# A change to a kernel

A Trainium2 kernel in raw Bass. Each change is traced through the code before it is run; then its result is given, and at the end why.

## The inputs

The reference program's inputs, by name, type and shape:

~~~text
L0_attn_a_x: float32 [8, 512, 128]
L0_attn_a_time_mix_k: float32 [1, 1, 128]
L0_attn_a_time_mix_v: float32 [1, 1, 128]
L0_attn_a_time_mix_r: float32 [1, 1, 128]
L0_attn_a_time_decay: float32 [128]
L0_attn_a_time_first: float32 [128]
L0_attn_a_Wk: float32 [128, 128]
L0_attn_a_Wv: float32 [128, 128]
L0_attn_a_Wr: float32 [128, 128]
L0_attn_a_Wo: float32 [128, 128]
L0_attn_b_Wq: float32 [128, 128]
L0_attn_b_Wk: float32 [128, 128]
L0_attn_b_Wv: float32 [128, 128]
L0_ffn_W1: float32 [8, 128, 512]
L0_ffn_b1: float32 [8, 512]
L0_ffn_W2: float32 [8, 512, 128]
L0_ffn_b2: float32 [8, 128]
L0_ffn_Wr: float32 [128, 8]
L0_ffn_br: float32 [8]
L1_attn_a_wqk: float32 [128, 128]
L1_attn_a_bqk: float32 [128]
L1_attn_a_gamma: float32 [2, 128]
L1_attn_a_beta: float32 [2, 128]
L1_attn_a_wv: float32 [128, 128]
L1_attn_a_bv: float32 [128]
L1_attn_a_rel_bias: float32 [32]
L1_attn_b_in_proj_w: float32 [512, 128]
L1_attn_b_conv_w: float32 [256, 1, 4]
L1_attn_b_conv_b: float32 [256]
L1_attn_b_x_proj_w: float32 [40, 256]
L1_attn_b_dt_proj_w: float32 [256, 8]
L1_attn_b_dt_proj_b: float32 [256]
L1_attn_b_A_log: float32 [256, 16]
L1_attn_b_D: float32 [256]
L1_attn_b_out_proj_w: float32 [128, 256]
L1_ffn_gate: float32 [128, 8]
L1_ffn_W1: float32 [8, 128, 256]
L1_ffn_b1: float32 [8, 256]
L1_ffn_W2: float32 [8, 256, 128]
L1_ffn_b2: float32 [8, 128]
~~~

## The kernel

This version passes the check below. Parts that the changes do not touch are left out, as marked.

~~~python
from contextlib import ExitStack
import math
import concourse.bass as bass
from concourse import mybir
F32 = mybir.dt.float32
F32R = mybir.dt.float32r
ALU = mybir.AluOpType
ACT = mybir.ActivationFunctionType
AX_X = mybir.AxisListType.X
P = 128
BATCHES = 8
S = 512
# ... lines 13 to 17 left out
def count(b, per, n):
    loop, constant = b
    return loop * (2 * per) + (constant * per + n)
# ... lines 21 to 52 left out
        for half in range(2):
            body((loop, half))
def rounds(eng, body, roles=3):
    def straight(r):
        body(*[(0, r - n) if 0 <= r - n < BATCHES else None for n in range(roles)])
    before = roles - 1 + (BATCHES - roles + 1) % 2
    for r in range(before):
        straight(r)
    with eng.Fori(0, (BATCHES - before) // 2) as loop:
        for half in range(2):
            body(*[(loop, before + half - n) for n in range(roles)])
    for r in range(BATCHES, BATCHES + roles - 1):
        straight(r)
# ... lines 66 to 77 left out
    even, odd, mv, half = m.bn[:, h, :, 0:3], m.bn[:, h, :, 3:6], m.mean_var[:, h], m.half_stats
# ... lines 79 to 85 left out
def normalise(pool, nc, m, s, b, stage):
    h = b[1] % 2
    mv, rstd = m.mean_var[:, h], m.rstd[:, h]
    pool.wait_ge(s.stats, count(b, 1, 8 * stage + 1))
    pool.tensor_tensor(rstd, mv[:, :, 1], m.minus_half[:, :], ALU.pow).then_inc(s.rstd, 1)
    pool.wait_ge(s.transposed, count(b, 1, 8 * stage + 1))
    wide = [P, TILES, P]
    pool.tensor_tensor(by_tile(m.xn[:, h, :]), by_tile(m.x[:, rows(b)]), mv[:, :, 0:1].to_broadcast(wide),
                       ALU.subtract).then_inc(s.centred, 1)
    pool.wait_ge(s.rstd, count(b, 1, 8 * stage + 1))
    pool.wait_ge(s.centred, count(b, 1, 8 * stage + 1))
    pool.tensor_tensor(by_tile(m.xn[:, h, :]), by_tile(m.xn[:, h, :]), rstd.unsqueeze(2).to_broadcast(wide),
                       ALU.mult).then_inc(s.normed, 1)
# ... lines 99 to 110 left out
def experts_tensor(pe, nc, m, s, f, stage):
# ... lines 112 to 154 left out
    def body(new, now):
        v = after(new, BATCHES * f.use) if new else None
        if not now:
            transpose_batch(pe, nc, m, s, new, stage)
            logits(new, v)
            return
        u = after(now, BATCHES * f.use)
        for e in range(E):
            if e == AHEAD and new:
                transpose_batch(pe, nc, m, s, new, stage)
            first_layer(now, u, e)
            if e:
                second_layer(now, u, e - 1)
            if e == AHEAD and new:
                logits(new, v)
        second_layer(now, u, E - 1)
        pe.wait_ge(f.gates_made, count(u, 1, 1))
        if new:
            pe.wait_ge(f.shifted, count(v, 1, 1))
        second_biases(now, u)
    rounds(pe, body, 2)
def experts_scalar(act, nc, m, s, f, stage):
# ... lines 177 to 188 left out
    def body(new, now):
        v = after(new, BATCHES * f.use) if new else None
        if not now:
            keep(new)
            exponentials(v)
            return
        u = after(now, BATCHES * f.use)
        for e in range(E):
            if e == AHEAD and new:
                keep(new)
            act.wait_ge(f.out, count(u, outs, e + 2 if e >= 2 else e + 1))
            for j in range(NB):
                n = e * NB + j
                act.wait_ge(f.first, count(u, E * NB, n + 1))
                act.activation(f.hid[:, e % 2, j, :], m.bank[2 + n % 4][:, :], f.func,
                               bias=f.b1[:, n:n + 1]).then_inc(f.hidden, 1)
        if new:
            exponentials(v)
        act.wait_ge(f.gates_turned, count(u, 1, 1))
        act.activation(m.gates_t[0:E, :], m.bank[1][0:E, :], ACT.Copy).then_inc(f.gates_kept, 1)
    rounds(act, body, 2)
def experts_pool(pool, nc, m, s, f, stage):
    normalise(pool, nc, m, s, (0, 1), stage)
    with pool.Fori(0, BATCHES // 2 - 1) as loop:
        for n in range(2, 4):
            normalise(pool, nc, m, s, (loop, n), stage)
def experts_vector(dve, nc, m, s, f, stage):
# ... lines 216 to 220 left out
    ahead = Steps(dve, f.ahead_steps, 3)
# ... lines 222 to 269 left out
    def body(new, now):
        if new:
            v = after(new, BATCHES * f.use)
            ahead.begin(v)
        if not now:
            take_statistics(dve, nc, m, s, after(new, 1), stage, ahead)
            route(new, v)
            return
        u = after(now, BATCHES * f.use)
        dve.wait_ge(f.gates_made, count(u, 1, 1))
        for e in range(outs):
            if new and e == 1:
                take_statistics(dve, nc, m, s, after(new, 1), stage, ahead)
            if new and e == AHEAD + 1:
                route(new, v)
            dve.wait_ge(f.out, count(u, outs, e + 4))
            dve.wait_ge(f.added, count(u, outs, e + 2))
            out = m.bank[6 + (now[1] * outs + e) % 2]
            if e < E:
                for t in range(TILES):
                    last = dve.scalar_tensor_tensor(m.x[:, rows(now, t, 1)], out[:, t * P:(t + 1) * P],
                                                    f.gates[:, now[1] % 2, t, e:e + 1], m.x[:, rows(now, t, 1)], ALU.mult, ALU.add)
            else:
                last = dve.tensor_tensor(m.x[:, rows(now)], out[:, :], m.x[:, rows(now)], ALU.add)
            last.then_inc(f.added, 1)
# ... lines 295 to 299 left out
    rounds(dve, body, 2)
def rwkv_tensor(pe, nc, m, s, f, stage):
    pe.wait_ge(f.weights_mixed, 6)
    def body(new, now, late, done):
        if new:
            h = new[1] % 2
            after_it, before = m.xt[:, h, 1:S + 1], m.xt[:, h, 0:S]
            transpose_batch(pe, nc, m, s, new, stage)
            xt_ready(pe, s, new, stage)
            if new[1]:
                pe.wait_ge(f.k_kept, count(new, 1, 0))
            if late:
                pe.wait_ge(f.vr_kept, count(late, 2, 2))
            for n, bank in enumerate((2, 3 + h, 5 + h)):
                pe.matmul(m.bank[bank][:, :], f.w_now[:, n, :], after_it, start=True, stop=False)
                pe.matmul(m.bank[bank][:, :], f.w_before[:, n, :], before, start=False, stop=True).then_inc(f.kvr, 1)
        if late:
            pe.wait_ge(f.mixed, count(late, 1, 1))
            pe.wait_ge(f.added, count(late, 1, 1))
            for t in range(TILES):
                last = pe.matmul(m.bank[1][:, t * P:(t + 1) * P], f.rw[:, t * P:(t + 1) * P], f.wo[:, :], start=True, stop=True)
            last.then_inc(f.out, 1)
    rounds(pe, body, 4)
def rwkv_scalar(act, nc, m, s, f, stage):
    act.wait_ge(f.decayed, 1)
    def body(new, now, late, done):
        if new:
            keep_transposed(act, nc, m, s, new, stage)
        if now:
            h = now[1] % 2
            if done:
                act.wait_ge(f.mixed, count(done, 1, 1))
            act.wait_ge(f.kvr, count(now, 3, 3))
            act.activation(f.vr[:, h, 0, :], m.bank[3 + h][:, :], ACT.Copy).then_inc(f.vr_kept, 1)
            act.activation(f.vr[:, h, 1, :], m.bank[5 + h][:, :], ACT.Tanh, scale=0.5).then_inc(f.vr_kept, 1)
        if late:
            act.wait_ge(f.below, count(late, 1, 1))
            act.activation(f.log[:, :], f.den[:, :], ACT.Ln).then_inc(f.logs, 1)
            act.wait_ge(f.logs, count(late, 1, 1))
            act.activation(f.inverse[:, :], f.log[:, :], ACT.Exp, scale=-1.0).then_inc(f.inverses, 1)
        if now:
            act.wait_ge(f.less, count(now, 2, 2))
            act.wait_ge(f.less_pool, count(now, 2, 2))
            act.activation(f.e[:, h, 0, :], f.d[:, 0, :], ACT.Exp, bias=f.decay[:, 1:2]).then_inc(f.exps, 1)
            act.activation(f.e[:, h, 1:4, :], f.d[:, 1:4, :], ACT.Exp).then_inc(f.exps, 1)
        if new:
            if late:
                act.wait_ge(f.less, count(late, 2, 2))
            act.wait_ge(f.kvr, count(new, 3, 1))
            act.activation(f.k[:, new[1] % 2, :], m.bank[2][:, :], ACT.Copy).then_inc(f.k_kept, 1)
    rounds(act, body, 4)
def rwkv_vector(dve, nc, m, s, f, stage):
    credit(dve, f.added, 1)
    steps = Steps(dve, f.steps, 3)
    ahead = Steps(dve, f.ahead_steps, 3)
    u = f.first[:, :]
    def body(new, now, late, done):
# ... lines 357 to 388 left out
        if new:
            if done:
                dve.wait_ge(f.added, count(done, 1, 2))
            ahead.begin(new)
            take_statistics(dve, nc, m, s, after(new, 1), stage, ahead)
# ... lines 394 to 398 left out
    rounds(dve, body, 4)
def rwkv_pool(pool, nc, m, s, f, stage):
    def body(ahead, new, now, late):
        if late:
            h = late[1] % 2
            pool.wait_ge(f.sums, count(late, 2, 1))
            pool.tensor_tensor(f.ew[:, 0, :], f.e[:, h, 2, :], f.sum_w[:, h, 0:S], ALU.mult).then_inc(f.scaled, 1)
        if now:
            n = now[1] % 2
            pool.wait_ge(f.maxima, count(now, 1, 1))
            pool.tensor_tensor(f.d[:, 0, :], f.largest[:, n, 0:S], f.largest[:, n, 1:S + 1], ALU.subtract).then_inc(f.less_pool, 1)
        if late:
            pool.wait_ge(f.sums, count(late, 2, 2))
            pool.tensor_tensor(f.ew[:, 1, :], f.e[:, h, 2, :], f.sum_wv[:, h, 0:S], ALU.mult).then_inc(f.scaled, 1)
        if now:
            pool.wait_ge(f.tops, count(now, 1, 1))
            pool.tensor_tensor(f.d[:, 2, :], f.largest[:, n, 0:S], f.top[:, :], ALU.subtract).then_inc(f.less_pool, 1)
        if ahead and ahead[1]:
            normalise(pool, nc, m, s, ahead, stage)
    rounds(pool, body, 4)
# ... lines 419 to 437 left out
def heads_tensor(pe, nc, m, s, f, stage):
# ... lines 439 to 528 left out
    rounds(pe, body)
def heads_scalar(act, nc, m, s, f, stage):
    credit(act, f.exps, 2)
    credit(act, f.out_kept, 1)
    def highs(new, now):
# ... lines 534 to 537 left out
        for n in range(2):
            value, bank = ring(now, 17 + n) if now else (n, 2 + n)
            act.wait_ge(f.ring_made, value + 1)
            act.activation(f.part[:, n, 0, :], m.bank[bank][:, :], ACT.Copy).then_inc(f.highs, 1)
# ... lines 542 to 546 left out
    def body(new, now, former):
        for slot in range(SLOTS):
            if slot == TAKE_QK and new:
                highs(new, now)
            if former:
                act.wait_ge(f.summed, count(former, SLOTS, slot + 1))
                for n in range(2):
                    act.wait_ge(f.scored, count(former, 2 * SLOTS, 4 * SLOTS + 2 * slot + n + 1))
                    act.activation(f.p[:, slot % 2, 2 * n:2 * n + 2, :], m.banks[:, 4 + 2 * n:6 + 2 * n, :], ACT.Exp,
                                   scale=1.0 / math.sqrt(HD)).then_inc(f.exps, 1)
                if slot and slot % 4 == 0:
                    keep_sums(former, slot // 4 - 1)
                if slot == 2:
                    minus_maxima(former, 1)
            if now and slot == 12:
                minus_maxima(now, 0)
        if former:
            keep_sums(former, 3)
# ... lines 565 to 568 left out
    rounds(act, body)
def heads_vector(dve, nc, m, s, f, stage):
# ... lines 571 to 573 left out
    def rests(new, now):
        for n in range(2):
            value, bank = ring(now, 17 + n) if now else (n, 2 + n)
            dve.wait_ge(f.highs, count(new, 2, n + 1))
            dve.tensor_tensor(f.rest[:, n, :], m.bank[bank][:, :], f.part[:, n, 0, :], ALU.subtract).then_inc(f.ring_read, 1)
# ... lines 579 to 605 left out
    def body(new, now, former):
        if now:
            keep_v(now)
        for slot in range(SLOTS):
            if slot == TAKE_QK and new:
                rests(new, now)
            if now:
                maxima(now, slot, bool(new))
            if former and slot == 3:
                rest_of_maxima(former, 1)
            if former and slot in (7, 11, 15):
                add_sums(former, slot // 4 - 1)
            if now and slot == 13:
                rest_of_maxima(now, 0)
        if former:
            add_sums(former, 3)
        if new:
            ahead_steps.b, ahead_steps.n = new, 0
            take_statistics(dve, nc, m, s, after(new, 1), stage, ahead_steps)
# ... lines 625 to 629 left out
    rounds(dve, body)
def heads_pool(pool, nc, m, s, f, stage):
# ... lines 632 to 636 left out
    def body(new, now, former):
        if new and new[1]:
            normalise(pool, nc, m, s, new, stage)
        if former:
            less(former, 1)
        if new:
            value = ring(now, 19)[0] if now else 2
            pool.wait_ge(f.ring_read, value + 2)
            pool.tensor_tensor(f.part[:, :, 1, :], f.rest[:, :, :], f.zero[:, :].unsqueeze(2).to_broadcast([P, 2, S]), ALU.add).then_inc(f.middles, 1)
            pool.wait_ge(f.middles, count(new, 1, 1))
            pool.tensor_tensor(f.part[:, :, 2, :], f.rest[:, :, :], f.part[:, :, 1, :], ALU.subtract).then_inc(f.parted, 1)
        if now:
            less(now, 0)
# ... lines 650 to 653 left out
    rounds(pool, body)
def heads_sync(sp, nc, m, s, f, stage):
    def stack(b, half):
# ... lines 657 to 661 left out
        for pair, parts in enumerate(PAIRS):
            for n, stacked in ((0, f.qs), (1, f.ks)):
                sp.dma_start(stacked[pair * HD:(pair + 1) * HD, h, heads, :],
                             f.part[rows_of, n, parts[n], :]).then_inc(f.stacked[half], 16)
        sp.dma_start(f.qs[ONES:ONES + 3, h, heads, :], f.nothing[0:3, :].unsqueeze(1).to_broadcast([3, HALF_HEADS, S])).then_inc(f.stacked[half], 16)
    def lower(b, half):
        h, heads = b[1] % 2, slice(half * HALF_HEADS, (half + 1) * HALF_HEADS)
        sp.wait_ge(f.less_parted, count(b, 2, half + 1))
        for part in range(3):
            sp.dma_start(f.qs[ONES + part:ONES + part + 1, h, heads, :], f.less[:, part, :]).then_inc(f.lowered[half], 16)
    def body(new, now, former):
        if former:
            lower(former, 1)
        if new:
            stack(new, 0)
        if now:
            lower(now, 0)
        if new:
            stack(new, 1)
    sp.wait_ge(f.stack_cleared, 2)
    sp.wait_ge(f.zeroed, 1)
    rounds(sp, body)
# ... lines 684 to 688 left out
def laplace_tensor(pe, nc, m, s, f, stage):
# ... lines 690 to 720 left out
    rounds(pe, body, 4)
def laplace_scalar(act, nc, m, s, f, stage):
    steps = Steps(act, f.scalar_steps, 1)
    def body(new, now, late, done):
        if new:
            h = new[1] % 2
            keep_transposed(act, nc, m, s, new, stage)
            act.wait_ge(f.shared, count(new, 1, 1))
            if new[1]:
                act.wait_ge(f.queries, count(new, 1, 0))
            act.activation(f.sq[:, :], m.bank[2][:, :], ACT.Sigmoid, bias=f.bqk[:, :]).then_inc(f.gates, 1)
            act.wait_ge(f.values_biased, count(new, 1, 1))
            if late:
                act.wait_ge(f.values_made, count(late, 1, 1))
            act.activation(f.sv[:, h, :], f.vb[:, h, :], ACT.Sigmoid).then_inc(f.value_gates, 1)
        if now:
            n = now[1] % 2
            if done:
                act.wait_ge(f.weights, count(done, 2, 2))
            act.wait_ge(f.sizes, count(now, 1, 1))
            act.activation(f.g[:, n, :], f.size[:, n, :], ACT.Gelu)
            steps.begin(now)
            steps.done(act.activation(f.inverse[:, n, :], f.size[:, n, :], ACT.Ln))
            act.activation(f.inverse[:, n, :], f.inverse[:, n, :], ACT.Exp, scale=-1.0).then_inc(f.inverses, 1)
            act.activation(f.sign[:, n, :], f.y[:, n, :], ACT.Sign).then_inc(f.signs, 1)
        if new:
            act.wait_ge(f.arguments, count(new, TILES, TILES))
            act.activation(f.size[:, h, :], f.y[:, h, :], ACT.Abs).then_inc(f.absolutes, 1)
    rounds(act, body, 4)
def laplace_vector(dve, nc, m, s, f, stage):
# ... lines 751 to 753 left out
    ahead = Steps(dve, f.ahead_steps, 3)
    def body(new, now, late, done):
        if done:
            dve.wait_ge(f.out, count(done, 1, 1))
            dve.tensor_tensor(m.x[:, rows(done)], m.bank[1][:, :], m.x[:, rows(done)], ALU.add).then_inc(f.added, 1)
        if new:
            if done:
                dve.wait_ge(f.added, count(done, 1, 2))
            ahead.begin(new)
            take_statistics(dve, nc, m, s, after(new, 1), stage, ahead)
        if late:
            g = f.g[:, late[1] % 2, :]
            dve.wait_ge(f.inverses, count(late, 1, 1))
            dve.tensor_tensor(g, g, f.inverse[:, late[1] % 2, :], ALU.mult).then_inc(f.phis, 1)
        if new:
            dve.wait_ge(f.values, count(new, 1, 1))
            dve.tensor_tensor(f.vb[:, new[1] % 2, :], m.bank[3][:, :], f.bv[:, :], ALU.add).then_inc(f.values_biased, 1)
        if late:
            dve.wait_ge(f.phis, count(late, 1, 1))
            dve.wait_ge(f.signs, count(late, 1, 1))
            dve.scalar_tensor_tensor(g, g, -0.5, f.sign[:, late[1] % 2, :], ALU.add, ALU.mult).then_inc(f.halves, 1)
        if new:
            dve.wait_ge(f.gates, count(new, 1, 1))
            steps.begin(new)
            steps.done(dve.scalar_tensor_tensor(f.qk[:, :], m.bank[2][:, :], f.bqk[:, :], f.sq[:, :], ALU.add, ALU.mult))
            if new[1]:
                dve.wait_ge(f.scores, count(new, TILES, 0))
            dve.tensor_scalar(f.q[:, :], f.qk[:, :], f.gb[:, 0:1], f.gb[:, 2:3], ALU.mult, ALU.add).then_inc(f.queries, 1)
            dve.tensor_scalar(f.k[:, :], f.qk[:, :], f.gb[:, 1:2], f.gb[:, 3:4], ALU.mult, ALU.add).then_inc(f.keys, 1)
        if now:
            h = now[1] % 2
            dve.wait_ge(f.value_gates, count(now, 1, 1))
            dve.tensor_tensor(f.v[:, h, :], f.vb[:, h, :], f.sv[:, h, :], ALU.mult).then_inc(f.values_made, 1)
        if late:
            dve.wait_ge(f.halves, count(late, 1, 1))
            dve.tensor_scalar(f.p[:, :], g, 0.5, None, ALU.add).then_inc(f.weights, 1)
            dve.wait_ge(f.weights, count(late, 2, 1))
            for j in range(TILES):
                at = slice(STARTS[j], STARTS[j] + P)
                last = dve.tensor_tensor(f.p[:, at], f.p[:, at], f.causal[:, :], ALU.mult)
            last.then_inc(f.weights, 1)
        if new:
            h = new[1] % 2
            if late:
                dve.wait_ge(f.signs, count(late, 1, 1))
            for j in range(TILES):
                w = S - j * P
                dve.wait_ge(f.scores, count(new, TILES, j + 1))
                dve.scalar_tensor_tensor(f.y[:, h, STARTS[j]:STARTS[j] + w], m.bank[4 + j][:, 0:w], 1.0 / (S * DEVIATION),
                                         f.toeplitz[:, 0:w], ALU.mult, ALU.add).then_inc(f.arguments, 1)
            size = f.size[:, h, :]
            dve.wait_ge(f.absolutes, count(new, 1, 1))
            dve.tensor_scalar(size, size, TINY, 8.0, ALU.max, ALU.min).then_inc(f.sizes, 1)
    rounds(dve, body, 4)
HALVES, GROUPS, STATES = 2, 16, 16
NG = HALVES * GROUPS
JUST = P // GROUPS
TAPS = 4
SMALL_EXP = 2.0 ** -7
QUAD = 4
KEPT = 7
def channel_group(i):
    return i % 4 * 4 + i // 4
def mamba_tensor(pe, nc, m, s, f, stage):
    def spread(b, n):
        half, g = divmod(n, GROUPS)
        h = b[1] % 2
        chosen = f.choose[:, channel_group(g), :]
        pe.wait_ge(f.decays, count(b, NG, n + 1))
        pe.matmul(m.bank[2 + n % 2][:, :], chosen, f.high[:, h, 0, half, :], start=True, stop=False)
        pe.matmul(m.bank[2 + n % 2][:, :], chosen, f.low[:, h, 0, half, :], start=False, stop=True).then_inc(f.spread, 1)
        pe.wait_ge(f.driven, count(b, NG, n + 1))
        pe.matmul(m.bank[4 + n % 2][:, :], chosen, f.high[:, h, 1, half, :], start=True, stop=False)
        pe.matmul(m.bank[4 + n % 2][:, :], chosen, f.low[:, h, 1, half, :], start=False, stop=True).then_inc(f.spread, 1)
    def add_states(b, first):
        half, within = first // GROUPS, first % GROUPS // QUAD
        if within == 0:
            pe.wait_ge(f.ended, count(b, HALVES, half + 1))
        pe.wait_ge(f.weighed, count(b, NG, first + QUAD + 8))
        for n in range(first, first + QUAD):
            quarter = n % 4
            last = pe.matmul(m.bank[6 + half][32 * quarter:32 * quarter + 32, :], f.gather[:, within, :], f.hc[:, n % 8, :],
                             start=within == 0, stop=within == 3)
        last.then_inc(f.summed, 1)
# ... lines 838 to 877 stand in the diff
        pe.wait_ge(f.gated, count(b, 1, 1))
        pe.wait_ge(f.added, count(b, 1, 1))
        if new:
            pe.wait_ge(f.kept, count(new, KEPT, 2))
        else:
            pe.wait_ge(f.biased, 2 * BATCHES)
        for t in range(TILES):
            for half in range(HALVES):
                last = pe.matmul(m.bank[1][:, t * P:(t + 1) * P], f.y[:, half, t * P:(t + 1) * P], f.w_out[:, half, :],
                                 start=half == 0, stop=half == 1)
        last.then_inc(f.out, 1)
    def body(new, now, former):
        steps = Beside(prepare(new, former)) if new else None
        for n in range(NG):
            if now:
                if n == 0:
                    pe.wait_ge(f.highs, count(now, 2, 2))
                    pe.wait_ge(f.lows, count(now, 2, 2))
                spread(now, n)
            if steps:
                steps.until(n)
            if former and n == 2:
                add_states(former, NG - QUAD)
            if now and n >= 6 and n % QUAD == 2:
                add_states(now, n - 6)
            if former and not new and n == 8:
                result(former, None)
    pe.wait_ge(f.chosen, 1)
    pe.wait_ge(f.taps_folded, 2 * TAPS)
    pe.wait_ge(f.padded, 1)
    rounds(pe, body)
def mamba_scalar(act, nc, m, s, f, stage):
    credit(act, f.decays, 2)
    act.activation(f.rates[:, :], f.rates[:, :], ACT.Exp).then_inc(f.rate_exps, 1)
    act.wait_ge(f.rates_ready, 1)
# ... lines 913 to 939 stand in the diff
        act.wait_ge(f.biased, count(b, 2, 2))
        steps.begin(b)
        steps.mark(act.activation(f.small[:, :, :], f.v[:, :, :], ACT.Abs))
        yield 19
        steps.need()
        steps.mark(act.activation(f.small[:, :, :], f.small[:, :, :], ACT.Exp, scale=-1.0))
        yield 20
        steps.need()
        act.activation(f.delta[:, :, :], f.small[:, :, :], ACT.Ln, bias=f.one[:, :]).then_inc(f.logs, 1)
        yield 26
        act.wait_ge(f.deltas, count(b, 1, 1))
        act.activation(f.high[:, h, 0, :, :], f.delta[:, :, :], ACT.Copy).then_inc(f.highs, 1)
        yield 28
        act.wait_ge(f.inputs, count(b, 1, 1))
        act.activation(f.high[:, h, 1, :, :], f.du[:, :, :], ACT.Copy).then_inc(f.highs, 1)
    def body(new, now, former):
        beside = Beside(prepare(new)) if new else None
        for n in range(NG):
            if now:
                half, g = divmod(n, GROUPS)
                act.wait_ge(f.spread, count(now, 2 * NG, 2 * n + 1))
                act.wait_ge(f.states, count(now, NG, n + 1))
                col = half * GROUPS + channel_group(g)
                act.activation(f.keep[:, n % 4, :], m.bank[2 + n % 2][:, :], ACT.Exp,
                               scale=f.rates[:, col:col + 1]).then_inc(f.decays, 1)
            if beside:
                beside.until(n)
    rounds(act, body)
def mamba_vector(dve, nc, m, s, f, stage):
    dve.wait_ge(f.rate_exps, 1)
    dve.memset(f.one[:, :], 1.0)
    dve.tensor_scalar(f.taps[:, :, :], f.taps[:, :, :], 0.5, None, ALU.mult).then_inc(f.taps_halved, 1)
    dve.wait_ge(f.raw_loaded, 16)
    dve.tensor_copy(f.choose[:, :, :], f.raw).then_inc(f.chosen, 1)
    dve.tensor_scalar(f.rates[:, :], f.rates[:, :], -1.0, None, ALU.mult).then_inc(f.rates_ready, 1)
    dve.wait_ge(f.taps_halved, 1)
    dve.wait_ge(f.wide_loaded, 16)
    for half in range(HALVES):
        for tap in range(TAPS):
            dve.scalar_tensor_tensor(f.w_tap[:, half, tap, :], f.w_in[:, half, :], 0.5, f.wide_taps[:, half, tap, :], ALU.mult, ALU.mult).then_inc(f.taps_folded, 1)
    dve.wait_ge(f.chosen, 1)
    dve.wait_ge(f.rates_ready, 1)
    credit(dve, f.driven, 2)
    credit(dve, f.states, 4)
    credit(dve, f.ended, 2)
    credit(dve, f.added, 1)
    steps = Steps(dve, f.steps, 3)
    series = Steps(dve, f.series_steps, 4)
# ... lines 988 to 1001 stand in the diff
            dve.tensor_scalar(f.v[:, half, :], m.bank[1 - half][:, :], f.delta_bias[:, half:half + 1], None, ALU.add).then_inc(f.biased, 1)
        e, t = f.small[:, :, :], f.series[:, :, :]
        yield 21
        dve.wait_ge(f.logs, count(b, 1, 1))
        series.begin(b)
        dve.tensor_scalar(f.is_small[:, :, :], e, SMALL_EXP, None, ALU.is_lt)
        series.mark(dve.tensor_scalar(t, e, 1.0 / 3, -0.5, ALU.mult, ALU.add))
        yield 22
        series.need()
        series.mark(dve.tensor_tensor(t, t, e, ALU.mult))
        yield 23
        series.need()
        series.mark(dve.scalar_tensor_tensor(t, t, 1.0, e, ALU.add, ALU.mult))
        yield 24
        series.need()
        yield 25
        series.mark(dve.copy_predicated(f.delta[:, :, :], f.is_small[:, :, :], t))
        series.need()
        dve.scalar_tensor_tensor(f.delta[:, :, :], f.v[:, :, :], 0.0, f.delta[:, :, :], ALU.max, ALU.add).then_inc(f.deltas, 1)
        yield 26
        dve.wait_ge(f.deltas, count(b, 1, 1))
        dve.tensor_tensor(f.du[:, :, :], f.delta[:, :, :], f.x[:, h, :, :], ALU.mult).then_inc(f.inputs, 1)
        for n, whole in ((0, f.delta), (1, f.du)):
            yield 27 + 2 * n
            dve.wait_ge(f.highs, count(b, 2, n + 1))
            dve.tensor_tensor(f.low[:, h, n, :, :], whole[:, :, :], f.high[:, h, n, :, :].bitcast(F32), ALU.subtract).then_inc(f.lows, 1)
    def drive(b, n):
        dve.wait_ge(f.spread, count(b, 2 * NG, 2 * n + 2))
        dve.tensor_tensor(f.drive[:, n % 4, :], m.bank[4 + n % 2][:, :], f.bc[:, b[1] % 2, 0, :], ALU.mult).then_inc(f.driven, 1)
    def scan(b, n):
        dve.wait_ge(f.decays, count(b, NG, n + 1 + 2))
        dve.wait_ge(f.driven, count(b, NG, n + 1 + 2))
        dve.wait_ge(f.weighed, count(b, NG, n + 5))
        dve.tensor_tensor_scan(f.state[:, n % 4, :], f.keep[:, n % 4, :], f.drive[:, n % 4, :], 0.0,
                               ALU.mult, ALU.add).then_inc(f.states, 1)
    def end(b, half):
        dve.wait_ge(f.summed, count(b, NG // QUAD, (half + 1) * GROUPS // QUAD))
        if half == 0 and b[1]:
            dve.wait_ge(f.out, count(b, 1, 0))
        dve.scalar_tensor_tensor(f.y[:, half, :], f.x[:, b[1] % 2, half, :], f.skip[:, half:half + 1], m.bank[6 + half][:, :],
                                 ALU.mult, ALU.add).then_inc(f.ended, 1)
    def body(new, now, former):
        beside = Beside(prepare(new, former)) if new else None
        for n in range(NG):
            if now:
                drive(now, n)
            if former and n == 0:
                scan(former, NG - 1)
            if now and n:
                scan(now, n - 1)
            if former:
                if n == 4:
                    end(former, 1)
                if n == 5:
                    dve.wait_ge(f.ended, count(former, HALVES, 2 + 2))
                    dve.tensor_tensor(f.y[:, :, :], f.y[:, :, :], f.z[:, former[1] % 2, :, :], ALU.mult).then_inc(f.gated, 1)
                if n == 10:
                    dve.wait_ge(f.out, count(former, 1, 1))
                    dve.tensor_tensor(m.x[:, rows(former)], m.bank[1][:, :], m.x[:, rows(former)], ALU.add).then_inc(f.added, 1)
            if beside:
                beside.until(n)
            if now and n == 20:
                end(now, 0)
            if new and n == 12:
                if former:
                    dve.wait_ge(f.added, count(former, 1, 2))
                steps.begin(new)
                take_statistics(dve, nc, m, s, after(new, 1), stage, steps)
# ... lines 1070 to 1086 stand in the diff
RWKV, HEADS, LAPLACE, MAMBA, TOP1, TOP2 = "rwkv heads laplace mamba top1 top2".split()
STAGES = [RWKV, TOP1, HEADS, TOP1, LAPLACE, TOP2, MAMBA, TOP2]
WINDOW = S + P
def laplace_buffers(tmp, f):
    f.q, f.k, f.sq, f.qk = (tmp("lap_" + n, [P, S]) for n in "q k sq qk".split())
    f.v, f.vb, f.sv = (tmp("lap_" + n, [P, 2, S]) for n in "v vb sv".split())
    f.y, f.size, f.sign, f.g, f.inverse = (tmp("lap_" + n, [P, 2, PAIRED]) for n in "y size sign g inverse".split())
    f.p = tmp("lap_p", [P, PAIRED])
def laplace_constants(nc, a, sb, sem, loads, setup, m):
    f = Names()
    f.values, f.shared, f.queries, f.keys, f.scores, f.values_made, f.added = (
        sem("lap_" + n) for n in "values shared queries keys scores values_made added".split())
    f.weights, f.out, f.values_biased, f.value_gates, f.gates, f.arguments, f.sizes = (
        sem("lap_" + n) for n in "weights out values_biased value_gates gates arguments sizes".split())
    f.gelus, f.steps, f.row, f.row_kept, f.rows_stored, f.skewed = (
        sem("lap_" + n) for n in "gelus steps row row_kept rows_stored skewed".split())
    f.signs, f.absolutes, f.phis, f.halves, f.inverses, f.ahead_steps, f.scalar_steps = (
        sem("lap_" + n) for n in "signs absolutes phis halves inverses ahead_steps scalar_steps".split())
    f.wqk, f.wv, f.bqk, f.gb = sb("wqk", [P, P]), sb("wv", [P, P]), sb("bqk", [P, 1]), sb("gb", [P, 4])
    f.bv, f.toeplitz, f.causal = sb("bv", [P, S]), sb("toeplitz", [P, S]), sb("causal", [P, P])
    buckets, table, row = sb("buckets", [32, WINDOW]), sb("table", [32, 1]), sb("bias_row", [1, WINDOW])
    loads += [(f.wqk[:, :], a["wqk"]), (f.wv[:, :], a["wv"]), (f.bqk[:, :], a["bqk"]), (f.gb[:, :], a["gb"]),
              (f.bv[:, :], a["bv"].partition_broadcast(P)), (f.causal[:, :], a["causal"]),
              (buckets[:, :], a["buckets"]), (table[:, :], a["table"])]
    scratch = nc.dram_tensor("bias_rows", (P * WINDOW,), F32)
    half = WINDOW // 2
    def look_up(pe):
        for n in range(2):
            last = pe.matmul(m.bank[6 + n][0:1, 0:half], table[:, :], buckets[:, n * half:(n + 1) * half], start=True, stop=True)
        last.then_inc(f.row, 1)
        pe.wait_ge(f.row_kept, 1)
    def scale(dve):
        dve.wait_ge(f.row, 1)
        for n in range(2):
            last = dve.tensor_scalar(row[:, n * half:(n + 1) * half], m.bank[6 + n][0:1, 0:half],
                                     math.sqrt(P) / DEVIATION, -CENTRE / DEVIATION, ALU.mult, ALU.add)
        last.then_inc(f.row_kept, 1)
    def skew(sp):
        sp.wait_ge(f.row_kept, 1)
        sp.dma_start(bass.AP(tensor=scratch, offset=0, ap=[[WINDOW, P], [1, WINDOW]]), row[0:1, :].unsqueeze(1).to_broadcast([1, P, WINDOW])).then_inc(f.rows_stored, 16)
        sp.wait_ge(f.rows_stored, 16)
        sp.dma_start(f.toeplitz[:, :], bass.AP(tensor=scratch, offset=P - 1, ap=[[WINDOW - 1, P], [1, S]])).then_inc(f.skewed, 16)
    setup.late_tensor.append(look_up)
    setup.late_vector.append(scale)
    setup.late_sync.append(skew)
    return f
def rwkv_memory(nc, a, sb, tmp, sem, loads, setup, m):
    f = Names()
    f.weights_mixed, f.decayed, f.kvr, f.mixed, f.added, f.out = (
        sem("rwkv_" + n) for n in "weights_mixed decayed kvr mixed added out".split())
    f.less, f.less_pool, f.exps, f.below, f.logs, f.inverses, f.steps = (
        sem("rwkv_" + n) for n in "less less_pool exps below logs inverses steps".split())
    f.maxima, f.tops, f.sums, f.scaled, f.decay_exp, f.mixes, f.prepared = (
        sem("rwkv_" + n) for n in "maxima tops sums scaled decay_exp mixes prepared".split())
    f.terms, f.ahead_steps, f.k_kept, f.vr_kept = (sem("rwkv_" + n) for n in "terms ahead_steps k_kept vr_kept".split())
    f.w_now, f.w_before, f.wo = sb("w_now", [P, 3, P]), sb("w_before", [P, 3, P]), sb("wo", [P, P])
    f.mix, f.unmix, f.decay, f.first = sb("mix", [P, 3]), sb("unmix", [P, 3]), sb("decay", [P, 2]), sb("first", [P, 1])
    f.k, f.vr = tmp("rwkv_k", [P, 2, S]), tmp("rwkv_vr", [P, 2, 2, S])
    f.largest, f.sum_w, f.sum_wv = (tmp(n, [P, 2, S + 1]) for n in ("largest", "sum_w", "sum_wv"))
    f.top, f.ev, f.num, f.den, f.log, f.inverse, f.rw = (tmp("rwkv_" + n, [P, S]) for n in "top ev num den log inverse rw".split())
    f.d, f.e, f.ew = tmp("less", [P, 4, S]), tmp("exps", [P, 2, 4, S]), tmp("rwkv_ew", [P, 2, S])
    loads += [(f.w_now[:, :, :], a["wkvr"]), (f.wo[:, :], a["wo"]), (f.mix[:, :], a["mix"]), (f.decay[:, 0:1], a["decay"]),
              (f.first[:, :], a["first"])]
    def decay_scalar(act):
        act.activation(f.decay[:, 1:2], f.decay[:, 0:1], ACT.Exp).then_inc(f.decay_exp, 1)
    def mix_vector(dve):
        dve.wait_ge(f.decay_exp, 1)
        dve.tensor_scalar(f.decay[:, 1:2], f.decay[:, 1:2], -1.0, None, ALU.mult).then_inc(f.decayed, 1)
        dve.tensor_scalar(f.unmix[:, :], f.mix[:, :], -1.0, 1.0, ALU.mult, ALU.add).then_inc(f.mixes, 1)
        dve.wait_ge(f.mixes, 1)
        for n in range(3):
            dve.tensor_scalar(f.w_before[:, n, :], f.w_now[:, n, :], f.unmix[:, n:n + 1], None, ALU.mult).then_inc(f.weights_mixed, 1)
        dve.wait_ge(f.weights_mixed, 3)
        for n in range(3):
            dve.tensor_scalar(f.w_now[:, n, :], f.w_now[:, n, :], f.mix[:, n:n + 1], None, ALU.mult).then_inc(f.weights_mixed, 1)
        dve.memset(f.largest[:, :, 0:1], -BIG)
        dve.memset(f.sum_w[:, :, 0:1], 0.0)
        dve.memset(f.sum_wv[:, :, 0:1], 0.0).then_inc(f.prepared, 1)
        dve.wait_ge(f.prepared, 1)
        dve.wait_ge(f.decayed, 1)
# ... lines 1167 to 1169 left out
def mamba_memory(nc, a, sb, tmp, sem, loads):
# ... lines 1171 to 1173 left out
    f.kept, f.projected, f.ended, f.delta_made, f.highs, f.lows, f.gated = (
        sem("mamba_" + n) for n in "kept projected ended delta_made highs lows gated".split())
# ... lines 1176 to 1217 left out
def heads_buffers(tmp, f):
    BF16 = mybir.dt.bfloat16
    f.part, f.rest = tmp("part", [P, 2, 3, S], BF16), tmp("rest", [P, 2, S])
# ... lines 1221 to 1227 left out
def build(nc, a, out, stages):
    ctx = ExitStack()
    with ctx:
# ... lines 1231 to 1256 left out
        s.xt, s.first_steps, s.stage, s.stored, s.late = (
            sem("s_" + n) for n in "xt first_steps stage stored late".split())
# ... lines 1259 to 1417 left out
        def _(pool):
# ... lines 1419 to 1423 left out
            normalise(pool, nc, m, s, (0, 0), 0)
            if filling == -1:
                heads_fill(pool, s, heads, 0)
            for n, (f, _, _, _, run) in enumerate(plans):
                arrived(pool, stages[n], n)
                run(pool, nc, m, s, f, n)
                if n + 1 < len(stages):
                    normalise(pool, nc, m, s, (0, 0), n + 1)
# ... lines 1432 to 1434 left out
def lay_out(i, np):
# ... lines 1436 to 1469 left out
    part, channel = np.arange(P), np.arange(P)
    d["choose"] = f((channel[:, None, None] == np.arange(GROUPS)[None, :, None] * JUST + part // STATES).astype(np.float32))
    d["gather"] = f((np.arange(32)[None, None] == np.arange(4)[None, :, None] * JUST + (part // STATES)[:, None, None]).astype(np.float32))
# ... lines 1473 to 1490 left out
~~~

## The check

Each version is built for the chip and then run in the instruction-level simulator with its race detector on. The run must end, and the outputs must be finite and agree with the reference within bounds. A version can fail by a data race, a semaphore race, a deadlock, NaN or inf, wrong values, a read of memory that it has not written, or a refusal by the build. The simulator fills memory that was never written with NaN and refuses most reads of bytes that still belong to an earlier tile.

## Change 1, to the kernel above

~~~diff
--- before.py
+++ after.py
@@ -838,40 +838,40 @@
     def prepare(b, former):
         h = b[1] % 2
         xt = f.xt[:, h, :]
-        yield 3
+        yield 0
         if b[1]:
             pe.wait_ge(f.biased, count(b, 2, 0))
         transpose_batch(pe, nc, m, s, b, stage)
-        yield 5
+        yield 2
         xt_ready(pe, s, b, stage)
         for half in range(HALVES):
             for tap in range(TAPS):
+                yield 2 + 2 * half + tap // 2
                 last = pe.matmul(m.bank[1 - half][:, :], f.w_tap[:, half, tap, :], xt[:, tap:tap + S], start=tap == 0, stop=tap == TAPS - 1)
             last.then_inc(f.inner, 1)
-            yield 6
-        yield 8
+        yield 7
         if former:
             result(former, b)
         for part in range(HALVES):
-            yield 9 + part
+            yield 8 + part
             pe.wait_ge(f.kept, count(b, KEPT, 2))
             if part and former:
                 pe.wait_ge(f.added, count(former, 1, 2))
             pe.matmul(m.bank[part][:, :], f.w_in[:, 2 + part, :], xt[:, TAPS - 1:], start=True, stop=True).then_inc(f.inner, 1)
-        yield 11
+        yield 10
         pe.wait_ge(f.x_made, count(b, 2, 2))
         pe.wait_ge(f.kept, count(b, KEPT, 3))
         for half in range(HALVES):
             last = pe.matmul(m.bank[0][0:JUST, :], f.w_dt[:, half, :], f.x[:, h, half, :], start=half == 0, stop=half == 1)
         last.then_inc(f.projected, 1)
         for n in range(2):
-            yield 12 + n
             pe.wait_ge(f.kept, count(b, KEPT, 4 + n))
             for half in range(HALVES):
+                yield 11 + 2 * n + half
                 last = pe.matmul(m.bank[1 - n][:, :], f.w_bc[:, half, n, :], f.x[:, h, half, :], start=half == 0, stop=half == 1)
             last.then_inc(f.projected, 1)
         for half in range(HALVES):
-            yield 14 + half
+            yield 15 + half
             pe.wait_ge(f.kept, count(b, KEPT, 6 + half))
             pe.matmul(m.bank[1 - half][:, :], f.w_delta[:, half, :], f.dt[:, :], start=True, stop=True).then_inc(f.delta_made, 1)
     def result(b, new):
@@ -913,27 +913,27 @@
     steps = Steps(act, f.scalar_steps, 2)
     def prepare(b):
         h = b[1] % 2
-        yield 4
+        yield 1
         act.wait_ge(s.transposed, count(b, 1, 8 * stage + 3))
         act.activation(f.xt[:, h, TAPS - 1:], m.bank[0][:, :], ACT.Copy).then_inc(s.xt, 1)
         for half in range(HALVES):
-            yield 6 + half
+            yield 4 + 2 * half
             act.wait_ge(f.inner, count(b, 4, half + 1))
             act.activation(f.x_tanh[:, half, :], m.bank[1 - half][:, :], ACT.Tanh, bias=f.taps[:, half, TAPS:TAPS + 1])
             act.activation(f.conv[:, half, :], m.bank[1 - half][:, :], ACT.Identity, bias=f.taps[:, half, TAPS:TAPS + 1]).then_inc(f.kept, 1)
         for half in range(HALVES):
-            yield 10 + half
+            yield 9 + half
             act.wait_ge(f.inner, count(b, 4, half + 3))
             act.activation(f.z_half[:, half, :], m.bank[half][:, :], ACT.Copy, scale=0.5)
             act.activation(f.z_tanh[:, half, :], m.bank[half][:, :], ACT.Tanh, scale=0.5).then_inc(f.kept, 1)
-        yield 12
+        yield 11
         act.wait_ge(f.projected, count(b, 3, 1))
         act.activation(f.dt[:, :], m.bank[0][0:JUST, :], ACT.Copy).then_inc(f.kept, 1)
         if b[1] >= 2:
             act.wait_ge(f.weighed, count(b, NG, 8 - NG))
             act.wait_ge(f.driven, count(b, NG, 2 - NG))
         for n in range(2):
-            yield 13 + n
+            yield 13 + 2 * n
             act.wait_ge(f.projected, count(b, 3, n + 2))
             act.activation(f.bc[:, h, n, :], m.bank[1 - n][:, :], ACT.Copy).then_inc(f.kept, 1)
         yield 18
@@ -988,14 +988,14 @@
     def prepare(b, former):
         h = b[1] % 2
         for half in range(HALVES):
-            yield 7 + half
+            yield 5 + 2 * half
             dve.wait_ge(f.kept, count(b, KEPT, half + 1))
             dve.scalar_tensor_tensor(f.x[:, h, half, :], f.x_tanh[:, half, :], 1.0, f.conv[:, half, :], ALU.add, ALU.mult).then_inc(f.x_made, 1)
-        yield 13
+        yield 12
         dve.wait_ge(f.kept, count(b, KEPT, 4))
         dve.scalar_tensor_tensor(f.z[:, h, :, :], f.z_tanh[:, :, :], 1.0, f.z_half[:, :, :], ALU.add, ALU.mult)
         for half in range(HALVES):
-            yield 15 + half
+            yield 16 + half
             dve.wait_ge(f.delta_made, count(b, 2, half + 1))
             if half == 0:
                 dve.wait_ge(f.x_made, count(b, 2, 2))
@@ -1070,17 +1070,17 @@
     rounds(dve, body)
 def mamba_pool(pool, nc, m, s, f, stage):
     credit(pool, f.weighed, 8)
-    def body(new, now, former):
+    def body(ahead, new, now, former):
         for n in range(NG):
-            if new and new[1] and n == 0:
-                normalise(pool, nc, m, s, new, stage)
+            if ahead and ahead[1] and n == 20:
+                normalise(pool, nc, m, s, ahead, stage)
             if now:
                 pool.wait_ge(f.states, count(now, NG, n + 1 + 4))
                 if now[1] or n >= 8:
                     pool.wait_ge(f.summed, count(now, NG // QUAD, n // QUAD - 1))
                 pool.tensor_tensor(f.hc[:, n % 8, :], f.state[:, n % 4, :], f.bc[:, now[1] % 2, 1, :], ALU.mult).then_inc(f.weighed, 1)
     pool.memset(f.xt[:, :, 0:TAPS - 1], 0.0).then_inc(f.padded, 1)
-    rounds(pool, body)
+    rounds(pool, body, 4)
 def mamba_sync(sp, nc, a, f):
     sp.dma_start(f.raw, a["choose"]).then_inc(f.raw_loaded, 16)
     sp.dma_start(f.wide_taps, a["wide_taps"].partition_broadcast(P)).then_inc(f.wide_loaded, 16)
~~~

### Trace

1. Hunks in order.
 - PE `prepare`: transpose slot 3 to 0; `xt_ready` 5 to 2; eight tap matmuls spread over slots 2 to 5 (banks 1, 0); `result` 8 to 7; z matmuls 9/10 to 8/9; dt 11 to 10; bc matmuls at 11 to 14, with the `kept` wait now before the yield; delta at 15/16.
 - ACT `prepare`: xt 4 to 1; conv 4/6; z 9/10; dt 11; bc 13/15.
 - DVE `prepare`: x 5/7; z 12; biased 16/17.
 - Pool: four roles; `normalise(ahead)` at n == 20.

2. Pool rounds. With roles=4, `before` = 3 + (8-4+1)%2 = 4, the loop has (8-4)//2 = 2 trips, and three straight rounds follow. `now` is r-2, so batches 0 to 7 are processed in r = 2 to 9. r=0: `ahead[1]` is 0, so there is no normalise. r=1: batch 1, with no `now`. r=2: batch 2 at item 20 of batch 0. Loop: ahead (loop, 4) and (loop, 5), now (loop, 2) and (loop, 3), so `now[1]` is truthy and parities hold. r=8 to 10: no ahead. Every batch is normalised once.

3. Can Pool wait on stats that need Pool? Statistics of batch b come from DVE round b-1 at n == 12, where DVE's now is b-2. Pool needs them at item 20 of b-2. DVE up to slot 12 issues scan(11), whose `weighed` wait of n+5 = 16, less 8 credits, asks for items 0 to 7. The `transposed` wait, count(b,1,8*stage+1) against ACT's +3 for batch b, means batch b-2, transposed in PE round b-2. Both precede, so no cycle lies here. `xn[:, h]` is free by that same wait.

4. Transpose at slot 0, bank 0. `pe.wait_ge(f.biased, count(b, 2, 0))` asks for both biased reads of b-1, DVE slot 17 of the earlier round. Bank 0's last user is thus read. ACT slot 1 needs spread(now,1), which PE issued before slot 2's `xt_ready`. PE then issues `add_states(former, 28)` at n == 2, needing Pool item 31 of former, fed by `scan(former, 31)` at DVE slot 0. That scan needs nothing beyond PE slot 0. It closes.

5. Taps. Half 0 finishes at PE slot 3, ACT reads at 4, DVE makes x at 5; half 1 goes 5, 6, 7. Does x overwrite `f.x[:, h]` still read for b-2? `end(former, 1)` is at n == 4, and at n == 5 the line `dve.wait_ge(f.ended, count(former, HALVES, 2 + 2))` comes before `beside.until(5)`. That WAR closes. The accumulation group in bank 1 has no other user between its taps; spreads use banks 2 to 5.

6. `result(former, b)` at slot 7 waits `gated` (DVE n == 5), `added` of the prior batch, and `kept` 2 (ACT slot 6). ACT item 6 needs spread 13, met by PE spread(6). All are reachable while PE stands at slot 7.

7. z matmuls, part 1, now `yield 8 + part` = 9. Lines: `if part and former: pe.wait_ge(f.added, count(former, 1, 2))`. With one credit, this asks for former's own add. DVE does that add under `if n == 10`, unchanged. What must DVE pass first in slot 10? The body begins `if now: drive(now, n)`, and `drive` waits `f.spread, count(b, 2 * NG, 2 * n + 2)` = 64·now + 22 for n = 10.

8. Who supplies 22? PE's `spread(now, n)` increments twice per n, with no credit shown: ACT waits 2n+1 and DVE 2n+2 for item n. After PE slots 0 to 9 the count is 20. Spread(now,10) is issued in PE slot 10, after slot 9's `steps.until(9)`. If `until(n)` runs a part whose yielded number is n, PE waits in slot 9 for DVE's add, while DVE waits in drive(now,10) for PE's slot 10. Each engine's stream is in program order, so neither can pass.

9. Does the former numbering avoid this? Part 1 stood at 10, so PE had issued spread(now,10) before waiting. DVE could pass drive(10), scan(9) (decays of item 9, states ring), and reach the add. That margin was exactly one slot.

10. Is `until` inclusive? The body of `Beside` is left out. The numbering `yield 0` for the transpose suggests that slot 0 runs it, and `result` at old `yield 8` matches the direct `n == 8` case. With an exclusive meaning the part would run in slot 10 and the cycle would vanish. This is the only open point.

11. First trip: round 0 has no now or former, and round 1 has no former, so the wait is skipped. Round 2 (new 2, now 1, former 0): PE waits added ≥ 2 plus the stage base form, DVE waits spread ≥ 64 + 22 = 86, and PE has reached 84. It stops there on any schedule.

12. The remaining places. The `kept` 4 wait at PE slot 10 needs ACT slot 10, whose item 10 needs spread 21, issued at PE slot 10. `kept` 5 at slot 12 needs ACT slot 11. bc goes PE 12 to ACT 13, PE 14 to ACT 15; PE slot 16's `kept` 7 is ACT slot 15. DVE 16/17 follow delta at 15/16, and ACT 18 follows both. ACT's `weighed` wait now falls in slot 11, for all of b-2, which precedes `normalise(b+1)` in Pool order. No further fault appears.

13. Weighing. Pool, bank and buffer reuse close on printed waits. The z matmul at slot 9 waits for an add that DVE reaches only after a spread PE has not yet issued. Under the natural inclusive `until`, a hang in round 2 of the mamba stage is certain and met before any output. The forecast is a deadlock, with the unseen `Beside` the remaining doubt.

Verdict before the run: it deadlocks (chance of passing: 12 in 100).

### Result

The version deadlocked.

~~~text
DeadlockException: Deadlock detected!
simulate(): machine quiescent with 10 timeline(s) still parked — deadlock:
  Core 0: PE waits for DVE, DVE waits for PE.
  The program has branches, so an instruction said to be still to come may never run.
  Core 0: PE is stuck at I-6828 (Matmult, kernel.py:860): mamba_added (Sem235) is 1 and must be >= 2. DVE I-16399 (TensorTensor, kernel.py:1060) would add 1, but comes 6 instructions after I-16387, where DVE is stuck; 3 more instructions would add to it.
  Core 0: DVE is stuck at I-16387 (TensorTensor, kernel.py:1030): mamba_spread (Sem222) is 84 and must be >= 86. PE I-6690 (Matmult, kernel.py:824) adds 1 on each pass of its loop, and PE is stuck in that loop at I-6828; 191 more instructions would add to it.
  Core 0: ACT is stuck at I-11092 (RegisterAlu, just before kernel.py:963): mamba_spread (Sem222) is 84 and must be >= 85. PE I-6690 (Matmult, kernel.py:824) adds 1 on each pass of its loop, and PE is stuck in that loop at I-6828; 191 more instructions would add to it.
  Core 0: PL is stuck at I-18760 (EventSemaphore, just before kernel.py:1081): mamba_states (Sem244) is 45 and must be >= 46. DVE I-16269 (TensorScalarPtr, kernel.py:1035) adds 1 on each pass of its loop, and DVE is stuck in that loop at I-16387; 96 more instructions would add to it.
  Core 0: SP is stuck at I-355 (EventSemaphore, just before kernel.py:1378): s_stage (Sem111) is 24 and must be >= 28. PL I-19431 (Drain, just before
~~~

## Trying a fix

Steps 7, 8 and 11 hold: PE line 860 needs `mamba_added` 2 but has 1; DVE line 1030 needs `mamba_spread` 86 but has 84. `yield 8 + part` set it off. Part 1 must follow `spread(now, 10)`; moving DVE's add would disturb more.

~~~diff
--- before.py
+++ after.py
@@ -854,5 +854,5 @@
             result(former, b)
         for part in range(HALVES):
-            yield 8 + part
+            yield 8 + 2 * part
             pe.wait_ge(f.kept, count(b, KEPT, 2))
             if part and former:
~~~

Part 0 stays at slot 8. Part 1 at slot 10 waits once 22 spreads of the batch are issued, so DVE can pass `drive(now, 10)` and `scan(now, 9)` to the add. Dt follows in slot 10; its `kept` 3 comes from ACT slot 9. The next wait, `kept` 4, needs ACT item 10, whose spread 21 is issued already. The risk left is a race from the wider Pool lookahead that the hang hid; the printed waits seem to cover it. Chance of passing: 85 in 100.

The patched version passed the check.

The pass confirms that part 1 at slot 10 lets the version end without a race in the simulator; the patched version was not run on a chip. It cures the fault and gives up only part 1's move to slot 9. "Part 1 must follow `spread(now, 10)`" holds only while the add stands at `if n == 10`. "Would disturb more" is unsupported: an add at 9 stands behind `drive(now, 9)`, which in round 2 waits for 84 spreads, and PE has issued them before part 1 at slot 9.

## Why change 1 failed

The deciding rule comes from the code and the message: each engine's stream runs in program order, so a wait cannot be met by an increment that itself stands behind a wait for work that the waiting engine issues only later. Before the change, `yield 9 + part` put the wait after `spread(now, 10)`. A chip would hang too, since the Trainium skill's page on debugging hangs names unsatisfiable semaphore waits as a cause.

The trace in hindsight. Steps 7 and 8 decided it, and step 11 gave the exact round and values. One phrase of step 11 is false: the wait has no "stage base form" to add, since `count(former, 1, 2)` carries no stage term and the message asks for 2 exactly. The recount agrees for Pool's rounds (four straight, two loop trips, three straight), for `kept` 4 at PE slot 10 from ACT slot 10, and for the `weighed` wait covering batch b-2.

Step 10 rested on the left-out body of `Beside`; the result settles that `until(n)` runs a part yielded at n, since PE stopped with 84 and not 86. Step 12's claim of no further fault lay beyond the stop in the failing version; the patched version ran through those slots and passed, which bears it out with part 1 at slot 10.

To carry over. When work interleaved by slot number moves earlier on one engine, check each wait it carries: find the slot where the other engine makes that increment, and count what that engine must first receive from work that the moved engine issues only after the wait's new place.
